# A change to a kernel

A Trainium2 kernel in raw Bass. Each change is traced through the code before it is run; then its result is given, and at the end why.

## The inputs

From the reference program:

~~~python
kernel_name = 'mk_prb_d1_jaxref_r4_d8c6cd'
~~~

The reference program's inputs, by name, type and shape:

~~~text
L0_attn_x: float32 [8, 1024, 256]
L0_attn_in_proj_w: float32 [1160, 256]
L0_attn_conv_w: float32 [640, 4]
L0_attn_conv_b: float32 [640]
L0_attn_dt_bias: float32 [8]
L0_attn_lambda_base: float32 [8, 32]
L0_attn_theta_base: float32 [8, 32]
L0_attn_theta_w1: float32 [256, 48]
L0_attn_theta_w2: float32 [48, 256]
L0_attn_viscosity_eta: float32 [8, 32]
L0_attn_D: float32 [8]
L0_attn_norm_w: float32 [512]
L0_attn_out_proj_w: float32 [256, 512]
L0_ffn_router_w: float32 [256, 8]
L0_ffn_router_b: float32 [8]
L0_ffn_expert_w: float32 [8, 256, 256]
L0_ffn_expert_b: float32 [8, 256]
~~~

## The kernel

This version passes the check below. Parts that the changes do not touch are left out, as marked.

~~~python
import concourse.bass as bass
from concourse import mybir
from contextlib import ExitStack
import math
F32 = mybir.dt.float32
I32 = mybir.dt.int32
ALU = mybir.AluOpType
ACT = mybir.ActivationFunctionType
AX_X = mybir.AxisListType.X
P = 128
BATCH, SEQ, D_MODEL = 8, 1024, 256
TOKENS = BATCH * SEQ
KT = D_MODEL // P
D_INNER, HEADS, HEADDIM, NBLK, LORA, D_CONV = 512, 8, 64, 32, 48, 4
PAIRS = HEADS // 2
# ... lines 16 to 19 left out
MT = 256
TPM = MT // P
CH = 64
CPT, CPM = P // CH, MT // CH
MPS = SEQ // MT
# ... lines 25 to 44 left out
def mixer_and_experts(nc, x, const, halvings, cols, w_in, w_small, w_lora1, w_lora2, w_out, rows, w_exp, b_exp, out):
    ctx = ExitStack()
    with ctx:
# ... lines 48 to 125 left out
        with nc.Block() as block:
            @block.sync
            def _(sp):
                for dst, src in ((cst[:, :], const), (col[:, :], cols), (win[:, :, :], w_in), (wsm[:, :, :], w_small),
                                 (wl1[:, :, :], w_lora1), (wl2[:, :], w_lora2), (wout[:, :, :], w_out),
                                 (rowc[:, 0:HEADS], rows[0:1, 0:HEADS].broadcast_to([P, HEADS])),
                                 (rowc[:, HEADS:], rows[0:1, HEADS:2 * HEADS].broadcast_to([P, HEADS]))):
# ... lines 133 to 140 left out
            def _(dve):
                with dve.Fori(0, HALF) as i:
                    for b in range(2):
# ... lines 144 to 166 left out
                        nc.vector.tensor_tensor(dt_tok[:, bass.ds(g * GROUP, GROUP), :], small[:, :, 0:HEADS],
                                                rowc[:, None, 0:HEADS].broadcast_to([P, GROUP, HEADS]), ALU.add).then_inc(a_read[b], 1)
                        nc.vector.tensor_tensor(logits[:, bass.ds(g * GROUP, GROUP), :], small[:, :, HEADS:],
                                                rowc[:, None, HEADS:].broadcast_to([P, GROUP, HEADS]), ALU.add).then_inc(a_read[b], 1)
# ... lines 171 to 239 left out
        def over(v, *shape):
            return v.broadcast_to([P, *shape])
        with nc.Block() as block:
            @block.sync
            def _(sp):
                sp.dma_start(w8, w_exp).then_inc(r_ew, 16)
                sp.dma_start(b8, b_exp.rearrange("e d -> (e d)")[None, :].broadcast_to([P, EXPERTS * D_MODEL]).rearrange("p (e d) -> p e d", e=EXPERTS)).then_inc(r_ew, 16)
                sp.dma_start(r_tiles.t[:, 0:2 * HEADS * NBLK], rows[0:1, 2 * HEADS:].broadcast_to([P, 2 * HEADS * NBLK])).then_inc(r_ew, 16)
# ... lines 248 to 333 left out
                nc.tensor.matmul(bank(3), k("before"), flat, start=True, stop=True).then_inc(rp, 1)
# ... lines 335 to 390 left out
                    for b in range(2):
                        act.wait_ge(e_added[b], GROUP * (i + 1))
                        act.dma_start(expert_d[bass.ds((2 * i + b) * GT, GT), :].rearrange("(t p) d -> p t d", p=P), e_out[b]).then_inc(e_stored[b], 16)
                for b in range(2):
                    act.wait_ge(e_stored[b], 16 * E_HALF)
            @block.vector
            def _(dve):
                with dve.Fori(0, E_HALF) as i:
                    for b in range(2):
                        dve.wait_ge(e_mm[b], i + 1)
                        dve.wait_ge(e_stored[b], 16 * i)
                        for t in range(GROUP):
                            e = dve.value_load(tile_expert[0:1, bass.ds((2 * i + b) * GROUP + t, 1)], min_val=0, max_val=EXPERTS - 1)
                            nc.vector.tensor_tensor(e_out[b][:, t, :], e_Y[b][:, t // 2, (t % 2) * D_MODEL:(t % 2 + 1) * D_MODEL],
                                                    b8[:, bass.ds(e, 1), :].rearrange("p o d -> p (o d)"), ALU.add).then_inc(e_added[b], 1)
# ... lines 406 to 412 stand in the diff
        grow = [r_tokens.take(PAIRS, MT) for _ in range(2)]
        b_up = [r_tokens.take(PAIRS, MT) for _ in range(2)]
        z_gate = [r_route.take(PAIRS, MT) for _ in range(2)]
        x_skip = [r_route.take(PAIRS, MT) for _ in range(2)]
        x_dt = [r_route.take(TPM, D_INNER) for _ in range(2)]
        end_dec = sb("end_dec", [P, CPM, PAIRS])
        head_dec = [sb(f"head_dec{b}", [P, CPM, PAIRS * 2]) for b in range(2)]
        x_pre = [r_expw.take(XBC_T, MT + D_CONV - 1) for _ in range(2)]
        conv = r_expw.take(XBC_T, MT)
        xbc = r_mixer.take(XBC_T, MT)
        xn_in = [r_mixer.take(KT, MT) for _ in range(2)]
        dt_in = [r_mixer.take(PAIRS, MT) for _ in range(2)]
        zero_dec = sb("zero_dec", [P, PAIRS * 2])
        cb_part = sb("cb_part", [P, 2, MT])[:, :, :]
        hidden = sb("hidden", [LORA + 1, MT])
# ... lines 428 to 435 left out
        level_e, level_b, level_c = ([v[1][:, :, n * P:(n + 1) * P] for n in range(2)] for v in (b_up, c_in, c_own))
# ... lines 437 to 444 left out
        made = {n: sem(n) for n in (
# ... lines 446 to 458 left out
            "grown", "bup", "wavedec", "cwave", "cin", "dwave", "cown",
# ... lines 460 to 462 left out
            "cb",
            "quadgrow", "bquad", "quaddec", "cquad", "dquad",
            "rmsd", "eidx",
# ... lines 466 to 479 left out
        def expand(v, *shape):
            return v.broadcast_to([v.shape[0], *shape])
        def two_ago(m, halved, per):
            if halved:
                return per * m
            return per * (m - 1) if not (isinstance(m, int) and m == 0) else 0
        def reference(v, ch, level):
            half = CH >> (level + 1)
            blocks = v[:, :, ch * P:(ch + 1) * P].rearrange("p q (n w) -> p q n w", w=2 * half)
            return [blocks[:, q] for q in range(PAIRS)], [blocks[:, q, :, half - 1:half].broadcast_to([P, P // (2 * half), 2 * half]) for q in range(PAIRS)]
        def sync_mixer(sp, halved):
            def load(i, j, first=False):
                m, b = MPS * i + j, j % 2
                if not first:
                    sp.wait_ge(s["zproj"], two_ago(m, halved, 2))
                    sp.wait_ge(s["lamdt"], two_ago(m, halved, 1))
                    sp.wait_ge(s["angle"], two_ago(m, halved, 1))
                    sp.sem_inc(passed, 1)
                sp.dma_start(xn_in[b], xnT_d[:, :, bass.ds(m * MT, MT)]).then_inc(xn_loaded[b], 16)
                for e in range(2):
                    src = dtT_d.rearrange("(q e) t -> e q t", e=2)[e:e + 1, :, bass.ds(m * MT, MT)]
                    sp.dma_start(dt_in[b][e * HEADDIM:(e + 1) * HEADDIM, :, :],
                                 src.broadcast_to([HEADDIM, PAIRS, MT])).then_inc(dt_loaded[b], 16)
            def replicate(i, j):
                m = MPS * i + j
                sp.wait_ge(s["cown"], m)
# ... lines 506 to 509 left out
                for at in range(0, P, NBLK):
                    sp.dma_start(rep[at:at + NBLK, 0:4, :], bc_d.rearrange("(n k) t -> k n t", n=4)).then_inc(s["repd"], 16)
# ... lines 512 to 520 left out
            def body(i, js, last):
                for j in js:
                    left = MPS - 1 - j if last else MPS
                    for ch in range(TPM):
                        load_x(i, j, ch)
                    if left >= 3:
                        load(i, j + 3)
                    store(i, j, 0)
                    if left >= 2:
                        replicate(i, j + 2)
                    store(i, j, 1)
            if halved:
# ... lines 533 to 537 left out
                        load(i, j)
                        replicate(i, j)
                        for ch in range(TPM):
                            load_x(i, j, ch)
                        for ch in range(TPM):
                            store(i, j, ch)
            else:
                load(0, 0, True)
                load(0, 1, True)
                replicate(0, 0)
                load(0, 2)
                replicate(0, 1)
                with sp.Fori(0, BATCH - 1) as i:
                    body(i, range(MPS), False)
                body(BATCH - 1, range(MPS), True)
# ... lines 553 to 559 stand in the diff
                for kt in range(KT):
                    last = nc.tensor.matmul(dst, win[:, kt, n * P:(n + 1) * P], xn_in[b][:, kt, :], start=(kt == 0), stop=(kt == KT - 1))
                return last
            def front_x(i, j):
                m, n, b = MPS * i + j, 2 * i + j // 2, j % 2
                pe.wait_ge(xn_loaded[b], 16 * n + 16)
                pe.wait_ge(s["zevac"], 2 * m)
                project(bank_a[:, 0:MT], 0, b)
                project(bank_a[:, MT:], 1, b).then_inc(s["xproj"], 1)
                project(bank_b[:, 0:MT], 2, b)
                project(bank_b[:, MT:], 3, b).then_inc(s["xproj"], 1)
                pe.wait_ge(s["xevac"], 3 * m + 1)
                project(bank_a[:, 0:MT], 4, b)
                for kt in range(KT):
                    last = nc.tensor.matmul(bank_a[0:LORA, MT:], wl1[:, kt, :], xn_in[b][:, kt, :], start=(kt == 0), stop=(kt == KT - 1))
                last.then_inc(s["xproj"], 1)
            def front_theta(i, j):
                m = MPS * i + j
                pe.wait_ge(s["xevac"], 3 * m + 3)
                for q in range(PAIRS):
                    dst = (bank_b, bank_a)[q // 2][:, (q % 2) * MT:(q % 2 + 1) * MT]
                    last = nc.tensor.matmul(dst, wl2[:, q * P:(q + 1) * P], hidden[:, :], start=True, stop=True)
                    if q % 2:
                        last.then_inc(s["thproj"], 1)
# ... lines 584 to 589 left out
            def front_turn(i, j):
                m = MPS * i + j
                pe.wait_ge(s["silu"], m + 1)
                if halved:
# ... lines 594 to 601 left out
            def back_scores(i, j, ch, turned=1):
# ... lines 603 to 610 left out
                pe.wait_ge(s["cown"], m + 1)
                if halved:
                    for level in range(LEVELS + 1):
# ... lines 614 to 618 left out
                        for e in range(2):
                            part = slice(e * HEADDIM, (e + 1) * HEADDIM)
                            for q in range(PAIRS):
                                lhs, rhs = (level_b[lb][part, q, :], level_c[lb][part, q, :]) if level < LEVELS else (wave[part, q, here], c_own[b][part, q, here])
# ... lines 623 to 625 left out
                pe.wait_ge(s["grown"], m + 1)
                pe.wait_ge(s["masked"], 2 * t)
                for q in range(PAIRS):
                    for e in range(2):
                        part = slice(e * HEADDIM, (e + 1) * HEADDIM)
                        last = nc.tensor.matmul(bank_s[:, e, q * P:(q + 1) * P], grow[b][part, q, here], c_own[b][part, q, here], start=True, stop=True)
                        if q == PAIRS - 1:
                            last.then_inc(s["scored"], 1)
            def back_update(i, j, ch, c):
                b, t = parity(j), (MPS * i + j) * TPM + ch
                u, rows_c = CPT * t + c, slice(c * CH, (c + 1) * CH)
                pe.wait_ge(s["bevac"], t + 1)
                pe.wait_ge(s["stated"], 2 * u)
                for q in range(PAIRS):
                    last = nc.tensor.matmul(bank_u[:, q * P:(q + 1) * P], b_tok[ch][rows_c, q, :], x_dt[j % 2][rows_c, ch, q * P:(q + 1) * P], start=True, stop=True)
                last.then_inc(s["upd"], 1)
# ... lines 642 to 661 left out
                for q in range(PAIRS):
                    nc.tensor.matmul(bank_o[:, 0:D_MODEL], g[ch][:, q, :], wout[:, q, :], start=(q == 0), stop=(q == PAIRS - 1))
                pe.wait_ge(s["squared"], t + 1)
                for q in range(PAIRS):
                    last = nc.tensor.matmul(bank_o[:, D_MODEL:D_MODEL + 1], gsq[:, q, :], k("ones")[:, 0:1], start=(q == 0), stop=(q == PAIRS - 1))
                last.then_inc(s["oproj"], 1)
            def body(i, js, last):
                for j in js:
                    left = MPS - 1 - j if last else MPS
                    if left >= 1:
                        front_z(i, j + 1)
                    back_scores(i, j, 0)
                    back_update(i, j, 0, 0)
                    if left >= 1:
                        front_turn(i, j + 1)
# ... lines 677 to 689 stand in the diff
            if halved:
                with pe.Fori(0, BATCH) as i:
                    for j in range(MPS):
                        front_x(i, j)
                        front_theta(i, j)
                        front_z(i, j)
                        front_turn(i, j)
                        for ch in range(TPM):
                            back_scores(i, j, ch)
                            for part in range(CPT):
                                back_update(i, j, ch, part)
                            back_y(i, j, ch)
                            back_out(i, j, ch)
            else:
                front_x(0, 0)
                front_theta(0, 0)
# ... lines 706 to 708 left out
                front_theta(0, 1)
# ... lines 710 to 712 left out
        def scalar_mixer(act, halved):
            epos = grow[1] if halved else decay
            def parity(j):
                return 0 if halved else j % 2
# ... lines 717 to 725 left out
                        ct = 2 * n + d
                        last = nc.scalar.activation(conv[:, ct, :], src[:, d, :], ACT.Identity, bias=c("conv_b", ct),
                                                    scale=c("conv_w", ct * D_CONV + D_CONV - 1))
                    if n == 2:
                        act.wait_ge(s["thproj"], 2 * m)
                        last = nc.scalar.activation(hidden[0:LORA, :], bank_a[0:LORA, MT:], ACT.Tanh)
                    last.then_inc(s["xevac"], 1)
            def front_z(i, j):
                m, b = MPS * i + j, j % 2
                act.wait_ge(s["gated"], two_ago(m, halved, TPM))
                act.wait_ge(s["xskip"], m)
                for h, src in enumerate((bank_b, bank_a)):
                    act.wait_ge(s["zproj"], 2 * m + h + 1)
                    nc.scalar.activation(z_gate[b][:, 2 * h:2 * h + 2, :], src.rearrange("p (n t) -> p n t", n=2), ACT.Silu).then_inc(s["zevac"], 1)
            def front_lambda(i, j):
# ... lines 741 to 748 stand in the diff
                    last = nc.scalar.activation(lam[:, q, :], lam[:, q, :], ACT.Identity, bias=c("lb", q), scale=c("eta", q))
                last.then_inc(s["lamd"], 1)
            def front_silu(i, j):
                m = MPS * i + j
                act.wait_ge(s["convd"], 15 * (m + 1))
                act.wait_ge(s["xturned"], TPM * m)
                act.wait_ge(s["xd"], m)
                act.wait_ge(s["repd"], 16 * REPS * m)
                nc.scalar.activation(xbc, conv, ACT.Silu).then_inc(s["silu"], 1)
            def front_skip(i, j):
                m, b = MPS * i + j, j % 2
                act.wait_ge(s["silu"], m + 1)
                act.wait_ge(s["gsum"], two_ago(m, halved, TPM))
                for q in range(PAIRS):
                    last = nc.scalar.activation(x_skip[b][:, q, :], xbc[:, q, :], ACT.Copy, scale=c("D", q))
                last.then_inc(s["xd"], 1)
# ... lines 765 to 777 stand in the diff
                act.wait_ge(s["fabs"], m + 1)
                nc.scalar.activation(quad, quad, ACT.Sin, scale=-TRIG, bias=k("halfpi")).then_inc(s["trig"], 1)
            def front_exp(i, j):
                m = MPS * i + j
                act.wait_ge(s["rsum"], 4 * (m + 1))
                act.wait_ge(s["wavedec"], m)
                act.wait_ge(s["quaddec"], m)
                act.wait_ge(s["cquad"], m)
                act.wait_ge(s["cin"], m)
                act.wait_ge(s["headdec"], m)
                if halved:
                    act.wait_ge(s["stated"], 2 * CPM * m)
                nc.scalar.activation(eneg, decay, ACT.Exp, scale=-1.0)
                nc.scalar.activation(end_dec[:, :, :], decay.rearrange("p q (c t) -> p c q t", c=CPM)[:, :, :, CH - 1], ACT.Exp, scale=-1.0).then_inc(s["negd"], 1)
                if halved:
                    act.wait_ge(s["tail"], m + 1)
                    nc.scalar.activation(epos, epos, ACT.Exp).then_inc(s["expd"], 1)
                else:
                    act.wait_ge(s["negd"], m + 1)
                    nc.scalar.activation(epos, decay, ACT.Exp).then_inc(s["expd"], 1)
# ... lines 798 to 812 left out
            def body(i, js, last):
                for j in js:
                    left = MPS - 1 - j if last else MPS
                    if left >= 1:
# ... lines 817 to 819 left out
                    if left >= 1:
                        front_skip(i, j + 1)
                        front_exp(i, j + 1)
                    if left >= 2:
                        front_x(i, j + 2)
                    back_b(i, j, 1)
                    if left >= 2:
                        front_lambda(i, j + 2)
                    back_square(i, j, 0)
                    if left >= 2:
# ... lines 830 to 832 left out
            if halved:
# ... lines 834 to 844 left out
                            back_levels(i, j, ch)
                            back_square(i, j, ch)
            else:
                front_x(0, 0)
                front_lambda(0, 0)
                front_silu(0, 0)
                front_z(0, 0)
                front_trig(0, 0)
                front_skip(0, 0)
                front_exp(0, 0)
                front_x(0, 1)
                front_lambda(0, 1)
                front_silu(0, 1)
                with act.Fori(0, BATCH - 1) as i:
                    body(i, range(MPS), False)
# ... lines 860 to 865 stand in the diff
                m, b = MPS * i + j, j % 2
                dst = x_pre[b][:, :, 0:D_CONV - 1]
                if j % MPS == 0:
                    nc.vector.memset(dst, 0.0).then_inc(s["halo"], 1)
                else:
                    dve.wait_ge(s["xevac"], 3 * m)
                    nc.vector.tensor_copy(dst, x_pre[1 - b][:, :, MT:]).then_inc(s["halo"], 1)
            def front_conv(i, j):
                m, b = MPS * i + j, j % 2
                dve.wait_ge(s["xevac"], 3 * m + 3)
                dve.wait_ge(s["halo"], m + 1)
                for tap in range(D_CONV - 1):
                    for ct in range(XBC_T):
                        if tap:
                            dve.wait_ge(s["convd"], 15 * m + (tap - 1) * XBC_T + ct + 1)
                        nc.vector.scalar_tensor_tensor(conv[:, ct, :], x_pre[b][:, ct, tap:tap + MT], c("conv_w", ct * D_CONV + tap),
                                                       conv[:, ct, :], ALU.mult, ALU.add).then_inc(s["convd"], 1)
            def front_clip(i, j):
# ... lines 884 to 891 stand in the diff
                                            ALU.min, ALU.max).then_inc(s["clipped"], 1)
            def front_sums(i, j):
                m = MPS * i + j
                dve.wait_ge(s["lamdt"], m + 1)
                dve.wait_ge(s["expd"], m)
                dve.wait_ge(s["grown"], m)
                dve.wait_ge(s["quadgrow"], m)
                for q in range(PAIRS):
                    nc.vector.tensor_tensor_scan(decay[:, q, :], k("restart"), lam[:, q, :], 0.0, ALU.mult, ALU.add).then_inc(s["rsum"], 1)
                dve.wait_ge(s["angle"], m + 1)
                dve.wait_ge(s["fracd"], m)
                dve.wait_ge(s["bup"], 4 * m)
                for q in range(PAIRS):
# ... lines 905 to 912 stand in the diff
                dve.wait_ge(s["upd"], two_ago(m, halved, CPM))
                dve.wait_ge(s["yout"], two_ago(m, halved, TPM))
                for ch in range(TPM):
                    dve.wait_ge(s["xturned"], TPM * m + ch + 1)
                    dt_col = dt_tok[:, bass.ds(m * TPM + ch, 1), :].rearrange("p o h -> p (o h)")[:, :, None]
                    nc.vector.tensor_tensor(x_dt[b][:, ch, :].rearrange("p (h d) -> p h d", h=HEADS), bank_t.rearrange("p (h d) -> p h d", h=HEADS),
                                            dt_col.broadcast_to([P, HEADS, HEADDIM]), ALU.mult).then_inc(s["xdt"], 1)
            def front_bc(i, j):
                m, b = MPS * i + j, parity(j)
                both = [P, PAIRS, MT]
                if halved:
                    by_chunk = [v.rearrange("p q (c t) -> p (q c) t", c=CPM) for v in (epos, decay)]
                    dve.wait_ge(s["quadgrow"], m)
                    dve.wait_ge(s["rsum"], 4 * (m + 1))
                    nc.vector.tensor_tensor(by_chunk[0], by_chunk[1], by_chunk[1][:, :, CH - 1:CH].broadcast_to([P, PAIRS * CPM, CH]), ALU.subtract).then_inc(s["tail"], 1)
                dve.wait_ge(s["trig"], m + 1)
                dve.wait_ge(s["expd"], m + 1)
                dve.wait_ge(s["yout"], two_ago(m, halved, TPM))
                nc.vector.tensor_tensor(grow[b], wave, epos, ALU.mult).then_inc(s["grown"], 1)
                dve.wait_ge(s["psum"], 4 * (m + 1))
                nc.vector.tensor_tensor(wave_dec, wave, eneg, ALU.mult).then_inc(s["wavedec"], 1)
# ... lines 934 to 943 stand in the diff
                    here = slice(c * CH, (c + 1) * CH)
                    nc.vector.scalar_tensor_tensor(b_up[b][:, :, here], grow[b][:, :, here], rep[:, 0, (c + 1) * CH - 1:(c + 1) * CH], quad_grow[:, :, here],
                                                   ALU.mult, ALU.subtract).then_inc(s["bup"], 1)
                dve.wait_ge(s["cquad"], m + 1)
                dve.wait_ge(s["cwave"], m + 1)
                nc.vector.tensor_tensor(c_in[b], c_in[b], eneg, ALU.add).then_inc(s["cin"], 1)
                dve.wait_ge(s["dquad"], m + 1)
                dve.wait_ge(s["dwave"], m + 1)
                nc.vector.tensor_tensor(c_own[b], c_own[b], quad if halved else quad_dec, ALU.add).then_inc(s["cown"], 1)
            def back_levels(i, j, ch):
                m, t = MPS * i + j, (MPS * i + j) * TPM + ch
                here = slice(ch * P, (ch + 1) * P)
                over_pairs = [P, PAIRS, P]
                dve.wait_ge(s["cown"], m + 1)
                def apart(level):
# ... lines 959 to 965 left out
                    own, ref = reference(decay, ch, level)
                    for q in range(PAIRS):
                        last = nc.vector.tensor_tensor(dst[:, q, :].rearrange("p (n w) -> p n w", w=CH >> level), own[q], ref[q], ALU.subtract)
                    last.then_inc(s["apart"], 1)
                    dve.wait_ge(s["apart"], ln + 1)
                    nc.vector.tensor_tensor(dst, dst, level_signs[:, level:level + 1, :].broadcast_to(over_pairs), ALU.mult).then_inc(s["signed"], 1)
                def add(level):
                    ln = (LEVELS + 1) * t + level
                    mask = level_masks[:, level:level + 1, :].broadcast_to(over_pairs)
                    for h in range(2):
# ... lines 976 to 979 left out
                        else:
# ... lines 981 to 983 left out
                            last = nc.vector.tensor_tensor(dst, dst, part_att, ALU.add).then_inc(s["lsum"], 1)
# ... lines 985 to 989 left out
                for level in range(LEVELS + 1):
                    if level + 1 < LEVELS:
                        apart(level + 1)
                    if level < LEVELS:
# ... lines 994 to 996 left out
                        nc.vector.tensor_tensor(level_c[level % 2], c_own[0][:, :, here], level_e[level % 2], ALU.mult).then_inc(s["lcdec"], 1)
                    add(level)
            def back_mask(i, j, ch):
                t = (MPS * i + j) * TPM + ch
                dve.wait_ge(s["yout"], t - 1 if ch else t)
                for h in range(2):
                    dve.wait_ge(s["scored"], 2 * t + h + 1)
                    nc.vector.tensor_tensor(att[ch][:, 4 * h:4 * h + 4, :], bank_s[:, h, :].rearrange("p (h t) -> p h t", h=4),
                                            k("causal")[:, None, :].broadcast_to([P, 4, P]), ALU.mult).then_inc(s["masked"], 1)
            def back_state(i, j, ch, c):
                u = ((MPS * i + j) * TPM + ch) * CPT + c
                dve.wait_ge(s["upd"], u + 1)
                dve.wait_ge(s["statein"], u)
                for e in range(2):
                    part = slice(e * HEADDIM, (e + 1) * HEADDIM)
                    new = bank_u[part, :].rearrange("p (q d) -> p q d", q=PAIRS)[:, :, part]
                    if halved:
                        for q in range(PAIRS):
                            last = nc.vector.scalar_tensor_tensor(state[part, q, :], state_in[c][part, q, part], end_dec[part, ch * CPT + c, q:q + 1], new[:, q, :], ALU.mult, ALU.add)
                    else:
                        last = nc.vector.tensor_tensor(state[part, :, :], new, state_in[c][part, :, part], ALU.add)
                    last.then_inc(s["stated"], 1)
            def back_gate(i, j, ch):
                b, t = j % 2, (MPS * i + j) * TPM + ch
                here = slice(ch * P, (ch + 1) * P)
                dve.wait_ge(s["yout"], t + 1)
                dve.wait_ge(s["oproj"], t - 1 if ch else t)
                dve.wait_ge(s["squared"], t - 1 if ch else t)
# ... lines 1025 to 1038 stand in the diff
                nc.vector.scalar_tensor_tensor(o_tile[ch][:, :], bank_o[:, 0:D_MODEL], rms[ch][:, :], x_tile[ch][:, :], ALU.mult, ALU.add).then_inc(s["final"], 1)
            def body(i, js, last):
                for j in js:
                    left = MPS - 1 - j if last else MPS
                    back_mask(i, j, 0)
                    back_state(i, j, 0, 0)
                    if left >= 1:
# ... lines 1046 to 1066 stand in the diff
            nc.vector.memset(state_in[1][:, :, :], 0.0).then_inc(m_zero, 1)
            if halved:
                dve.wait_ge(table_in, 32)
                with dve.Fori(0, BATCH) as i:
                    for j in range(MPS):
                        front_halo(i, j)
                        front_clip(i, j)
                        front_conv(i, j)
                        front_sums(i, j)
                        front_xdt(i, j)
                        front_bc(i, j)
                        front_sum(i, j)
                        for ch in range(TPM):
                            back_levels(i, j, ch)
# ... lines 1081 to 1086 stand in the diff
                front_clip(0, 0)
                front_conv(0, 0)
                front_sums(0, 0)
                front_xdt(0, 0)
                front_bc(0, 0)
                front_sum(0, 0)
                front_halo(0, 1)
                front_clip(0, 1)
                front_conv(0, 1)
                front_sums(0, 1)
                with dve.Fori(0, BATCH - 1) as i:
                    body(i, range(MPS), False)
# ... lines 1099 to 1104 stand in the diff
                m, n, b = MPS * i + j, 2 * i + j // 2, j % 2
                pool.wait_ge(dt_loaded[b], 32 * (n + 1))
                pool.wait_ge(s["lamsq"], m + 1)
                nc.gpsimd.tensor_tensor(theta, theta, dt_in[b], ALU.mult).then_inc(s["angle"], 1)
                pool.wait_ge(s["lamd"], m + 1)
                nc.gpsimd.tensor_tensor(lam, lam, dt_in[b], ALU.mult).then_inc(s["lamdt"], 1)
            def front_frac(i, j):
                m = MPS * i + j
                pool.wait_ge(s["rounded"], m + 1)
                pool.wait_ge(s["trig"], m)
                nc.gpsimd.tensor_tensor(frac, phase, whole, ALU.subtract).then_inc(s["fracd"], 1)
            def front_head(i, j):
                m, b = MPS * i + j, j % 2
                shape = [P, CPM * PAIRS, 2]
                pool.wait_ge(s["negd"], m + 1)
                nc.gpsimd.tensor_tensor(head_dec[b][:, :, :].rearrange("p c (q e) -> p (c q) e", e=2), end_dec[:, :, :].rearrange("p c q -> p (c q)")[:, :, None].broadcast_to(shape),
                                        k("ownhead")[:, None, :].broadcast_to(shape), ALU.mult).then_inc(s["headdec"], 1)
# ... lines 1122 to 1126 left out
            def front_cb(i, j):
                m = MPS * i + j
                b_both, c_re, c_im, re, im = rep[:, 0:2, :], rep[:, 2:3, :], rep[:, 3:4, :], rep[:, 4, :], rep[:, 5, :]
                pool.wait_ge(s["repd"], 16 * REPS * (m + 1))
                pool.wait_ge(s["cown"], m)
                nc.gpsimd.tensor_tensor(rep[:, 4:6, :], c_re.broadcast_to([P, 2, MT]), b_both, ALU.mult).then_inc(s["cb"], 1)
                nc.gpsimd.tensor_tensor(cb_part, c_im.broadcast_to([P, 2, MT]), b_both, ALU.mult).then_inc(s["cb"], 1)
                pool.wait_ge(s["cb"], 4 * m + 2)
                nc.gpsimd.tensor_tensor(re, re, cb_part[:, 1, :], ALU.subtract).then_inc(s["cb"], 1)
                nc.gpsimd.tensor_tensor(im, im, cb_part[:, 0, :], ALU.add).then_inc(s["cb"], 1)
            def front_bc(i, j):
# ... lines 1138 to 1140 left out
                nc.gpsimd.tensor_tensor(quad_grow, quad, epos, ALU.mult).then_inc(s["quadgrow"], 1)
                pool.wait_ge(s["rsum"], 4 * (m + 1))
                nc.gpsimd.tensor_tensor(quad_dec, quad, eneg, ALU.mult).then_inc(s["quaddec"], 1)
            def front_products(i, j):
                m = MPS * i + j
                both = [P, PAIRS, MT]
                b_ends = rep[:, 1, :].rearrange("p (c t) -> p c t", c=CPM)[:, None, :, CH - 1:CH]
                by_chunk = quad_grow.rearrange("p q (c t) -> p q c t", c=CPM)
                pool.wait_ge(s["quadgrow"], m + 1)
                nc.gpsimd.tensor_tensor(by_chunk, by_chunk, b_ends.broadcast_to([P, PAIRS, CPM, CH]), ALU.mult).then_inc(s["bquad"], 1)
                pool.wait_ge(s["quaddec"], m + 1)
                pool.wait_ge(s["wavedec"], m + 1)
                nc.gpsimd.tensor_tensor(eneg, rep[:, 3:4, :].broadcast_to(both), quad_dec, ALU.mult).then_inc(s["cquad"], 1)
                pool.wait_ge(s["cquad"], m + 1)
                pool.wait_ge(s["cb"], 4 * (m + 1))
                v = quad if halved else quad_dec
                nc.gpsimd.tensor_tensor(v, rep[:, 5:6, :].broadcast_to(both), v, ALU.mult).then_inc(s["dquad"], 1)
            def back_levels(i, j, ch):
                m, t = MPS * i + j, (MPS * i + j) * TPM + ch
                here = slice(ch * P, (ch + 1) * P)
                pool.wait_ge(s["cown"], m + 1)
                pool.wait_ge(s["cin"], m + 1)
                for level in range(LEVELS):
                    pool.wait_ge(s["lexpd"], LEVELS * t + level + 1)
                    pool.wait_ge(s["lscored"], 2 * ((LEVELS + 1) * t + max(level - 1, 0)))
                    nc.gpsimd.tensor_tensor(level_b[level % 2], wave[:, :, here], level_e[level % 2], ALU.mult).then_inc(s["lbdec"], 1)
            def back_state(i, j, ch, c):
                b, u = j % 2, ((MPS * i + j) * TPM + ch) * CPT + c
                pool.wait_ge(s["stated"], 2 * u + 2)
                if c:
                    pool.wait_ge(s["yout"], (MPS * i + j) * TPM + ch + 1)
                else:
                    pool.wait_ge(s["yout"], (MPS * i + j) * TPM + ch)
                shape = [P, PAIRS, 2, HEADDIM]
                dst = state_in[1 - c][:, :, :].rearrange("p q (e d) -> p q e d", e=2)
                if j == MPS - 1 and ch == TPM - 1 and c == CPT - 1:
                    by = zero_dec[:, :]
                elif halved:
                    by = None
                else:
                    by = head_dec[b][:, ch * CPT + c, :]
                own = k("ownhead")[:, None, :, None] if by is None else by.rearrange("p (q e) -> p q e", e=2)[:, :, :, None]
                nc.gpsimd.tensor_tensor(dst, state[:, :, None, :].broadcast_to(shape), own.broadcast_to(shape), ALU.mult).then_inc(s["statein"], 1)
            def back_gather(i, j, ch):
                n, t = MPS * i + j, (MPS * i + j) * TPM + ch
                pool.wait_ge(s["xplus"], TPM * n)
                pool.wait_ge(e_loaded2[ch], 16 * n)
                pool.sem_inc(passed, 1)
                nc.gpsimd.tensor_copy(e_index[ch][:, :], slot_of[:, bass.ds(t, 1)]).then_inc(s["eidx"], 1)
                pool.wait_ge(s["eidx"], t + 1)
                pool.sem_inc(passed, 1)
                pool.indirect_dma_start(e_tile[ch][:, :], None, expert_d, bass.IndirectOffsetOnAxis(ap=e_index[ch][:, :], axis=0)).then_inc(e_loaded2[ch], 16)
            def back_rms(i, j, ch):
                t = (MPS * i + j) * TPM + ch
                pool.wait_ge(s["meansq"], t + 1)
                pool.wait_ge(s["final"], t)
                nc.gpsimd.tensor_tensor(rms[ch][:, :], ms[ch][:, :], k("minushalf")[:, 0:1], ALU.pow).then_inc(s["rmsd"], 1)
# ... lines 1198 to 1223 stand in the diff
            pool.wait_ge(m_ready, 2)
            if halved:
                with pool.Fori(0, BATCH) as i:
                    for j in range(MPS):
                        front_dt(i, j)
                        front_cb(i, j)
                        front_frac(i, j)
                        front_skip(i, j)
                        front_head(i, j)
                        front_bc(i, j)
                        front_products(i, j)
                        for ch in range(TPM):
                            back_gather(i, j, ch)
                            back_levels(i, j, ch)
                            for part in range(CPT):
                                back_state(i, j, ch, part)
                            back_rms(i, j, ch)
            else:
                front_dt(0, 0)
                front_cb(0, 0)
# ... lines 1244 to 1248 left out
                front_dt(0, 1)
# ... lines 1250 to 1290 left out
def kernel(**inputs):
# ... lines 1292 to 1326 left out
    def spread(v):
        return np.broadcast_to(v.reshape(PAIRS, 2, 1, NBLK), (PAIRS, 2, 2, NBLK)).reshape(PAIRS, P).T
    lora2 = np.concatenate([a["attn_theta_w2"], a["attn_theta_base"].reshape(1, -1)])
    lora2 = np.broadcast_to(lora2.reshape(LORA + 1, PAIRS, 2, 1, NBLK), (LORA + 1, PAIRS, 2, 2, NBLK)).reshape(LORA + 1, PAIRS * P)
# ... lines 1331 to 1348 left out
~~~

## The check

Each version is built for the chip and then run in the instruction-level simulator with its race detector on. The run must end, and the outputs must be finite and agree with the reference within bounds. A version can fail by a data race, a semaphore race, a deadlock, NaN or inf, wrong values, a read of memory that it has not written, or a refusal by the build. The simulator fills memory that was never written with NaN and refuses most reads of bytes that still belong to an earlier tile.

## Change 1, to the kernel above

~~~diff
--- before.py
+++ after.py
@@ -406,7 +406,7 @@
         r_tokens.again(), r_route.again(), r_tiles.again(), r_expw.again()
         theta, lam, decay, phase, frac, whole, wave, eneg = (r_tokens.take(PAIRS, MT) for _ in range(8))
         quad = whole
-        wave_dec, quad_dec, quad_grow = theta, lam, phase
+        quad_grow = phase
         rep = r_expw.take(6, MT)
         c_in = [r_tokens.take(PAIRS, MT) for _ in range(2)]
         c_own = [r_tokens.take(PAIRS, MT) for _ in range(2)]
@@ -553,7 +553,6 @@
             for ch in range(TPM):
                 sp.wait_ge(o_stored[ch], 16 * MACROS)
         def tensor_mixer(pe, halved):
-            epos = grow[1] if halved else decay
             def parity(j):
                 return 0 if halved else j % 2
             def project(dst, n, b):
@@ -677,13 +676,13 @@
                     if left >= 2:
                         front_x(i, j + 2)
                     back_update(i, j, 0, 1)
+                    if left >= 2:
+                        front_theta(i, j + 2)
                     back_scores(i, j, 1, 2 if left >= 1 else 1)
                     back_y(i, j, 0)
                     back_update(i, j, 1, 0)
-                    if left >= 2:
-                        front_theta(i, j + 2)
+                    back_update(i, j, 1, 1)
                     back_out(i, j, 0)
-                    back_update(i, j, 1, 1)
                     back_y(i, j, 1)
                     back_out(i, j, 1)
             pe.wait_ge(m_ready, 2)
@@ -741,8 +740,8 @@
                 m = MPS * i + j
                 act.wait_ge(s["clipped"], 2 * m + 2)
                 act.wait_ge(s["rsum"], 4 * m)
-                act.wait_ge(s["cquad"], m)
-                act.wait_ge(s["cown"], m)
+                if halved:
+                    act.wait_ge(s["cquad"], m)
                 nc.scalar.activation(lam, theta, ACT.Square, scale=TWO_PI).then_inc(s["lamsq"], 1)
                 act.wait_ge(s["lamsq"], m + 1)
                 for q in range(PAIRS):
@@ -765,13 +764,8 @@
             def front_trig(i, j):
                 m = MPS * i + j
                 act.wait_ge(s["fracd"], m + 1)
-                act.wait_ge(s["grown"], m)
-                act.wait_ge(s["wavedec"], m)
-                act.wait_ge(s["quadgrow"], m)
-                act.wait_ge(s["quaddec"], m)
+                act.wait_ge(s["cown"], m)
                 if halved:
-                    act.wait_ge(s["dwave"], m)
-                    act.wait_ge(s["cown"], m)
                     act.wait_ge(s["lscored"], 2 * (LEVELS + 1) * TPM * m)
                 nc.scalar.activation(quad, frac, ACT.Abs).then_inc(s["fabs"], 1)
                 nc.scalar.activation(wave, frac, ACT.Sin, scale=TRIG)
@@ -860,6 +854,7 @@
                 body(BATCH - 1, range(MPS), True)
         def vector_mixer(dve, halved):
             epos = grow[1] if halved else decay
+            wave_dec, quad_dec = (theta, lam) if halved else (wave, quad)
             def parity(j):
                 return 0 if halved else j % 2
             def front_halo(i, j):
@@ -884,8 +879,8 @@
                 m = MPS * i + j
                 dve.wait_ge(s["lamsq"], m)
                 dve.wait_ge(s["psum"], 4 * m)
-                dve.wait_ge(s["cwave"], m)
-                dve.wait_ge(s["dwave"], m)
+                if halved:
+                    dve.wait_ge(s["dwave"], m)
                 for h, src in enumerate((bank_b, bank_a)):
                     dve.wait_ge(s["thproj"], 2 * m + h + 1)
                     nc.vector.tensor_scalar(theta[:, 2 * h:2 * h + 2, :], src.rearrange("p (n t) -> p n t", n=2), 0.25, -0.25,
@@ -905,8 +900,7 @@
                     start = k("quarter") if j % MPS == 0 else frac[:, q, MT - 1:MT]
                     nc.vector.tensor_tensor_scan(phase[:, q, :], expand(k("ones")[:, 0:1], MT), theta[:, q, :], start, ALU.mult, ALU.add).then_inc(s["psum"], 1)
                 dve.wait_ge(s["psum"], 4 * (m + 1))
-                dve.wait_ge(s["quadgrow"], m)
-                dve.wait_ge(s["quaddec"], m)
+                dve.wait_ge(s["cown"], m)
                 nc.vector.tensor_scalar(whole, phase, ROUND, -ROUND, ALU.add, ALU.add).then_inc(s["rounded"], 1)
             def front_xdt(i, j):
                 m, b = MPS * i + j, j % 2
@@ -934,10 +928,11 @@
                 dve.wait_ge(s["repd"], 16 * REPS * (m + 1))
                 dve.wait_ge(s["wavedec"], m + 1)
                 nc.vector.tensor_tensor(c_in[b], rep[:, 2:3, :].broadcast_to(both), wave_dec, ALU.mult).then_inc(s["cwave"], 1)
-                dve.wait_ge(s["cb"], 4 * (m + 1))
-                nc.vector.tensor_tensor(c_own[b], rep[:, 4:5, :].broadcast_to(both), wave if halved else wave_dec, ALU.mult).then_inc(s["dwave"], 1)
             def front_sum(i, j):
                 m, b = MPS * i + j, parity(j)
+                dve.wait_ge(s["cb"], 4 * (m + 1))
+                dve.wait_ge(s["wavedec"], m + 1)
+                nc.vector.tensor_tensor(c_own[b], rep[:, 4:5, :].broadcast_to([P, PAIRS, MT]), wave if halved else wave_dec, ALU.mult).then_inc(s["dwave"], 1)
                 dve.wait_ge(s["grown"], m + 1)
                 dve.wait_ge(s["bquad"], m + 1)
                 for c in range(CPM):
@@ -1025,14 +1020,17 @@
                 nc.vector.tensor_tensor(g[ch], bank_y.rearrange("p (q t) -> p q t", q=PAIRS), z_gate[b][:, :, here], ALU.mult).then_inc(s["gated"], 1)
                 dve.wait_ge(s["gated"], t + 1)
                 nc.vector.tensor_tensor(g[ch], g[ch], x_skip[b][:, :, here], ALU.add).then_inc(s["gsum"], 1)
-            def back_final(i, j, ch):
+            def back_ms(i, j, ch):
                 n, t = MPS * i + j, (MPS * i + j) * TPM + ch
                 dve.wait_ge(x_loaded[ch], 16 * n + 16)
                 dve.wait_ge(e_loaded2[ch], 16 * n + 16)
                 gate_col = gate[:, bass.ds(t, 1)]
                 nc.vector.scalar_tensor_tensor(x_tile[ch][:, :], e_tile[ch][:, :], gate_col, x_tile[ch][:, :], ALU.mult, ALU.add).then_inc(s["xplus"], 1)
                 dve.wait_ge(s["oproj"], t + 1)
+                dve.wait_ge(s["rmsd"], t - 1 if ch else t)
                 nc.vector.tensor_scalar(ms[ch][:, :], bank_o[:, D_MODEL:D_MODEL + 1], 1.0 / D_INNER, RMS_EPS, ALU.mult, ALU.add).then_inc(s["meansq"], 1)
+            def back_final(i, j, ch):
+                n, t = MPS * i + j, (MPS * i + j) * TPM + ch
                 dve.wait_ge(s["rmsd"], t + 1)
                 dve.wait_ge(s["xplus"], t + 1)
                 dve.wait_ge(o_stored[ch], 16 * n)
@@ -1046,21 +1044,23 @@
                         front_xdt(i, j + 1)
                         front_bc(i, j + 1)
                     back_state(i, j, 0, 1)
+                    if left >= 2:
+                        front_clip(i, j + 2)
                     back_mask(i, j, 1)
-                    if left >= 2:
-                        front_halo(i, j + 2)
-                        front_conv(i, j + 2)
                     back_gate(i, j, 0)
                     back_state(i, j, 1, 0)
                     if left >= 1:
                         front_sum(i, j + 1)
                     if left >= 2:
-                        front_clip(i, j + 2)
+                        front_halo(i, j + 2)
+                        front_conv(i, j + 2)
+                    back_state(i, j, 1, 1)
+                    back_ms(i, j, 0)
+                    back_gate(i, j, 1)
                     back_final(i, j, 0)
-                    back_state(i, j, 1, 1)
-                    back_gate(i, j, 1)
                     if left >= 2:
                         front_sums(i, j + 2)
+                    back_ms(i, j, 1)
                     back_final(i, j, 1)
             nc.vector.memset(hidden[32:LORA + 1, :], 1.0).then_inc(m_ready, 1)
             nc.vector.memset(state_in[0][:, :, :], 0.0).then_inc(m_zero, 1)
@@ -1081,6 +1081,7 @@
                             for part in range(CPT):
                                 back_state(i, j, ch, part)
                             back_gate(i, j, ch)
+                            back_ms(i, j, ch)
                             back_final(i, j, ch)
             else:
                 front_halo(0, 0)
@@ -1099,6 +1100,7 @@
                 body(BATCH - 1, range(MPS), True)
         def gpsimd_mixer(pool, halved):
             epos = grow[1] if halved else decay
+            wave_dec, quad_dec = (theta, lam) if halved else (wave, quad)
             def parity(j):
                 return 0 if halved else j % 2
             def front_dt(i, j):
@@ -1198,26 +1200,25 @@
             def body(i, js, last):
                 for j in js:
                     left = MPS - 1 - j if last else MPS
-                    back_gather(i, j, 0)
-                    back_gather(i, j, 1)
-                    if left >= 1:
-                        front_cb(i, j + 1)
                     back_state(i, j, 0, 0)
                     if left >= 1:
                         front_head(i, j + 1)
                         front_bc(i, j + 1)
                     back_state(i, j, 0, 1)
                     if left >= 1:
+                        front_cb(i, j + 1)
                         front_products(i, j + 1)
                     back_state(i, j, 1, 0)
+                    if left >= 2:
+                        front_dt(i, j + 2)
+                    back_rms(i, j, 0)
+                    back_state(i, j, 1, 1)
                     if left >= 1:
                         front_skip(i, j + 1)
-                    back_rms(i, j, 0)
-                    if left >= 2:
-                        front_dt(i, j + 2)
-                    back_state(i, j, 1, 1)
                     if left >= 2:
                         front_frac(i, j + 2)
+                    back_gather(i, j, 0)
+                    back_gather(i, j, 1)
                     back_rms(i, j, 1)
             pool.wait_ge(m_zero, 2)
             nc.gpsimd.memset(zero_dec[:, :], 0.0).then_inc(m_ready, 1)
~~~

### Trace

1. The hunks in order.
- Aliases: `wave_dec`, `quad_dec` leave the shared line. `quad_grow = phase` stays.
- `tensor_mixer`: drops its `epos`, and `front_theta(i, j + 2)` and `back_update(i, j, 1, 1)` move earlier.
- `front_lambda`: the `cquad` wait becomes halved-only and the `cown` wait goes.
- `front_trig`: four waits and the halved `dwave` wait are replaced by `cown >= m`.
- Vector and gpsimd mixers: `wave_dec, quad_dec = (theta, lam) if halved else (wave, quad)`.
- `front_clip`: the `cwave` wait goes and `dwave` becomes halved-only.
- `front_sums`: waits `cown >= m` before writing `whole`.
- The `c_own` product moves from `front_bc` to `front_sum`.
- `back_final` splits into `back_ms` and `back_final`, with a new `rmsd` wait.
- The vector body is reordered; the halved loop gains `back_ms`.
- Gpsimd body: both `back_gather` calls move from the top to near the end, and `front_cb`, `front_dt`, `front_skip` and `back_rms` move.

2. Are the new names bound everywhere they are used? `wave_dec` appears in vector `front_bc` and `front_sum`; `quad_dec` appears in vector `front_sum` and gpsimd `front_bc` and `front_products`. Both mixers bind them. Printed lines of the tensor mixer name no `epos`; some of its lines are left out. The operands stay in SBUF with the same shapes, so no legality question arises.

3. Does anything overwrite `wave` or `quad` while its decayed form is live? Non-halved, the readers are `cwave`, `dwave`, `cquad`, `dquad` and the last add, `cown`. The add follows waits on `dquad` and `dwave`, and `cin` waits on `cwave` and `cquad`. ACT's `front_trig(m)` waits `cown >= m`, and DVE writes `whole` (which is `quad`) after `cown >= m`. For m = 1 that is cown 1, given by `front_sum(0, 0)` before `front_sums(0, 1)`. No stall arises, and these rewrites are ordered.

4. Are `theta` and `lam` still protected with fewer waits? In this mode they hold only angle and lambda. `front_clip(m)` waits `lamsq >= m` and `psum >= 4m`, covering ACT's read and the scan. `front_lambda(m)` waits `rsum >= 4m`, covering the last reader of `lam`. Both hold.

5. Is the in-place decay ordered behind the first reader? DVE issues `tensor_tensor(grow[b], wave, epos...)` and then `tensor_tensor(wave_dec, wave, eneg...)`, which now writes `wave`. The wait between them is `psum >= 4 * (m + 1)`, not `grown`. Pool likewise reads `quad` for `quad_grow`, waits `rsum`, and writes `quad`. These are write-after-read pairs on one engine, over the same elements. The Trainium skill, under "VectorE: DVE Perf Modes", describes the stale same-engine case as read-after-write; it does not settle this pair. ACT's passing code waits `negd` before overwriting `decay`, so a report is possible. This stays an open risk.

6. Does the moved `c_own` product find its inputs? `front_sum` waits `cb >= 4(m+1)` and `wavedec >= m+1`. Pool runs `front_cb(j+1)` after `back_state(0,1)`, which needs `stated` and `yout` of chunk 0. PE issues `back_y(0)` before `back_update(1,0)`, and DVE reaches `front_sum(j+1)` after `back_state(1,0)`. No cycle appears there.

7. Can DVE's early `front_clip(i, j+2)` be met? It needs `thproj`, from PE's `front_theta(j+2)`, now before `back_scores(1)`. PE needs `xevac >= 3m+3` from ACT's `front_x(j+2)`, which stands after `front_exp(j+1)`. That needs `rsum` from the already issued `front_sums(j+1)`. DVE has passed `front_bc(j+1)`, so `expd` is present. PE's `back_update(1,1)` before `back_out(0)` needs `stated` from DVE's `back_state(1,0)`, which stands before `back_ms(0)`. Nothing printed closes a loop.

8. Gpsimd, first trip, i = 0, j = 0. The new order is `back_state(0,0)`, `front_head`, `front_bc`, `back_state(0,1)`, `front_cb`, `front_products`, `back_state(1,0)`, `front_dt(j+2)`, `back_rms(0)`, `back_state(1,1)`, `front_skip`, `front_frac`, `back_gather(0)`, `back_gather(1)`, `back_rms(1)`. Who supplies `back_rms(0)`? It executes `pool.wait_ge(s["meansq"], t + 1)` with t = 0, so it needs meansq 1. The increment is the `tensor_scalar(ms[ch]...)` in DVE's `back_ms(0, 0, 0)`.

9. What does `back_ms(0,0,0)` need first? Its lines run in order:
`dve.wait_ge(x_loaded[ch], 16 * n + 16)`
`dve.wait_ge(e_loaded2[ch], 16 * n + 16)`
With n = 0 the second needs `e_loaded2[0] >= 16`. The printed increment is on `pool.indirect_dma_start(e_tile[ch]...)` in `back_gather(0,0,0)`. Pool issues that only after `back_rms(0,0,0)` returns from its wait. DVE waits for the gather, Pool waits for meansq, and each lies behind the other in its own queue.

10. Could an earlier gather supply the count? The body calls `back_gather(i, j, 0)` for its own j, and no change made it `j + 1`. Part of the gpsimd prologue (1244-1248 and from 1250) is left out. The old body gathered macro 0 itself at its top with t = 0, and the count `16 * n` in its own wait fits one gather per macro. A prologue gather would already have put that count one ahead. At a middle trip, m = 5: rms needs meansq 11, ms needs `e_loaded2[0] >= 96`, and the five earlier gathers give 80. The shortage is the same. The last macro has the same order.

11. Could the old order show the same wait harmlessly? There both gathers were at the top of the body, before `back_rms`, so the loads were under way before the wait. In the halved loop `back_gather(i, j, ch)` also precedes `back_rms`. Only the non-halved body is inverted. Which mode runs is decided in unprinted lines; the reordered pipelined body is the evident main path.

12. Is the new `rmsd` wait harmful? For ch = 0 at t = 0 it asks for 0, and for ch = 1 at t = 1 also 0. For t = 2 it asks for 2, which earlier rms calls would give. It adds nothing to the cycle.

13. Weighing. The cycle between `back_rms(0)` → `meansq` → `back_ms(0)` → `e_loaded2[0]` → `back_gather(0)` holds on every schedule of the pipelined body, at its first trip. The same-engine overwrite of `wave` and `quad` occurs earlier in time, in the prologue, but whether it counts as a race is only possible. The forecast is a hang, with a data race as the runner-up.

Verdict before the run: it deadlocks (chance of passing: 4 in 100).

### Result

The version deadlocked.

~~~text
DeadlockException: Deadlock detected!
simulate(): machine quiescent with 5 timeline(s) still parked — deadlock:
  Core 0: PL waits for DVE, DVE waits for PL.
  The program has branches, so an instruction said to be still to come may never run.
  Core 0: PL is stuck at I-10844 (EventSemaphore, just before kernel.py:1199): meansq (Sem181) is 0 and must be >= 1. DVE I-6787 (TensorScalarPtr, kernel.py:1031) would add 1, but comes 3 instructions after I-12702, where DVE is stuck; 23 more instructions would add to it.
  Core 0: DVE is stuck at I-12702 (FusedRegOps, just before kernel.py:1028): e_gathered0 (Sem215) is 0 and must be >= 16. PL I-10881 (DMACopy, kernel.py:1194) would add 16, but comes 16 instructions after I-10844, where PL is stuck; 11 more instructions would add to it.
  Core 0: ACT is stuck at I-5350 (EventSemaphore, just before kernel.py:806): gsum (Sem180) is 1 and must be >= 2. DVE I-6693 (TensorTensor, kernel.py:1022) adds 1 on each pass of its loop, and DVE is stuck in that loop at I-12702; 23 more instructions would add to it.
  Core 0: SP is stuck at I-1458 (DMACopy, kernel.py:520): final (Sem183) is 0 and must be >= 1. DVE I-6799 (TensorScalarPtr, kernel.py:1037) would add 1, but comes 9 instructions after I-12702, where DVE is stuck; 23 more instructions would add to it.
  Core 0: PE is stuck at I-2242 (EventSemaphore, just before kernel.py:662): gsum (Sem180) is 1 and must be >= 2. DVE I-6693 (TensorTensor, kernel.py:1022) adds 1 on each pass of its loop, and DVE is stuck in that loop at I-12702; 23 more instructions would add to it.
~~~

## Trying a fix

Step 9 found this cycle: PL lacks meansq 1 at line 1199; DVE lacks 16 on e_gathered0 (`e_loaded2[0]`) before line 1028. A repair must issue chunk 0's gather before `back_rms(i, j, 0)`. Chunk 1's gather already precedes its own `back_rms`, so its late place stays.

~~~diff
--- before.py
+++ after.py
@@ -1212,4 +1212,5 @@
                     if left >= 2:
                         front_dt(i, j + 2)
+                    back_gather(i, j, 0)
                     back_rms(i, j, 0)
                     back_state(i, j, 1, 1)
@@ -1218,5 +1219,4 @@
                     if left >= 2:
                         front_frac(i, j + 2)
-                    back_gather(i, j, 0)
                     back_gather(i, j, 1)
                     back_rms(i, j, 1)
~~~

The moved gather asks only for `xplus` 2n and 16n on its load count, both supplied by earlier macros, so `back_ms` can raise `meansq`. At the later gather of chunk 1, `xplus` may already be 2n + 1; `back_final` waits order that increment after those counted. The in-place writes of `wave` and `quad` remain a risk, though the run passed the first of them without a report. A pass is likely. Chance of passing: 80 in 100.

The patched version passed the check.

The run passes and confirms that chunk 0's gather ahead of `back_rms(i, j, 0)` ends the wait cycle; the patched version was not run on a chip. The patch cures the fault. The word "must" in the try is too strict: DVE could instead raise `meansq` before its wait on `e_loaded2`, provided that nothing Pool runs ahead of the gather waits for DVE work behind that wait; this was not tried. The moved gather also waits for `eidx` t + 1, which its own copy supplies. It gives up the late place of that one gather, while chunk 1's stays after `front_frac`, ahead of `back_rms(i, j, 1)`. The halved loop already gathers before `back_rms` and needs no mending.

## Why change 1 failed

The deciding rule is queue order, as the message shows: a queue cannot reach an increment placed behind its own blocked wait. The Trainium skill, under "Debugging Trainium Hangs", names unsatisfiable semaphore waits as a cause of hangs, so a chip would hang too (not run). Before the change both gathers opened the Pool body, ahead of `back_rms`, so their loads were issued before Pool waited for a count that depends on them.

The trace in hindsight. The forecast of a hang before change 1 was run was right, and steps 8 and 9 decided it. Step 10's middle trip recounts correctly: at m = 5, `meansq` 11 and 96 against 80. Step 10 leaned partly on the left-out gpsimd prologue, and step 11 on the unprinted choice of mode. The message settles both: `e_gathered0` at 0 shows that no earlier gather supplied the count, and Pool's order, with the gather 16 instructions after the `back_rms` wait, is that of the pipelined body, since the halved loop gathers before `back_rms`. The other doubt, step 5's in-place overwrite of `wave` and `quad` without a wait for `grown` or `quadgrow`, also stands in the patched version, which the check accepts; that pair was not tried on a chip.

To carry over. When a block that raises a count, by itself or through a load that it starts, is moved later on one queue, check that no wait now ahead of it depends, directly or through other engines, on that count.
